# A change to a kernel

A Trainium2 kernel in Tile. Each change is traced through the code before it is run; then its result is given, and at the end why.

## The inputs

From the reference program:

~~~python
kernel_name = 'mk_sandwich_d1_jaxref_r4_80e32a'
_drawn_inputs = setup_inputs
def setup_inputs(seed: int=0):
    np.random.seed(seed)
    _w = jnp.asarray
    def _L0_attn_setup():
        import jax, jax.numpy as jnp
        import numpy as np
        EPS = 1e-06
        def _l2_norm(t):
            inv = 1.0 / jnp.linalg.norm(t, ord=2, axis=-2)
            return t * inv[:, None, :]
        key = jax.random.key(seed)
        ks = jax.random.split(key, 8)
        B, C, D = (16, 512, 256)
        s = 1.0 / np.sqrt(D)
        return {'x': jax.random.normal(ks[0], (B, C, D), dtype=jnp.float32), 'Wq': jax.random.normal(ks[1], (D, D), dtype=jnp.float32) * s, 'bq': jnp.zeros((D,), dtype=jnp.float32), 'Wk': jax.random.normal(ks[2], (D, D), dtype=jnp.float32) * s, 'bk': jnp.zeros((D,), dtype=jnp.float32), 'Wv': jax.random.normal(ks[3], (D, D), dtype=jnp.float32) * s, 'bv': jnp.zeros((D,), dtype=jnp.float32), 'gamma': jax.random.normal(ks[4], (1,), dtype=jnp.float32) * 0.1}
    _L0_attn_in = _L0_attn_setup()
    def _L0_ffn_setup():
        import jax, jax.numpy as jnp
        import numpy as np
        B, S, D, E, H, DO = (4, 512, 256, 8, 1024, 256)
        TOP_K = 2
        LN_EPS = 1e-05
        key = jax.random.key(seed)
        ks = jax.random.split(key, 9)
        s = 0.02
        return {'x': jax.random.normal(ks[0], (B, S, D), dtype=jnp.float32), 'W1': jax.random.normal(ks[1], (E, D, H), dtype=jnp.float32) * s, 'b1': jnp.zeros((E, H), dtype=jnp.float32), 'W2': jax.random.normal(ks[2], (E, H, DO), dtype=jnp.float32) * s, 'b2': jnp.zeros((E, DO), dtype=jnp.float32), 'gate_W': jax.random.normal(ks[3], (D, E), dtype=jnp.float32) * s, 'shared_W': jax.random.normal(ks[4], (D, DO), dtype=jnp.float32) * s, 'shared_b': jnp.zeros((DO,), dtype=jnp.float32), 'gamma': jnp.ones((DO,), dtype=jnp.float32), 'beta': jnp.zeros((DO,), dtype=jnp.float32)}
    _L0_ffn_in = _L0_ffn_setup()
    _d = {'L0_attn_x': _L0_attn_in['x'], 'L0_attn_Wq': _L0_attn_in['Wq'], 'L0_attn_bq': _L0_attn_in['bq'], 'L0_attn_Wk': _L0_attn_in['Wk'], 'L0_attn_bk': _L0_attn_in['bk'], 'L0_attn_Wv': _L0_attn_in['Wv'], 'L0_attn_bv': _L0_attn_in['bv'], 'L0_attn_gamma': _L0_attn_in['gamma'], 'L0_ffn_W1': _L0_ffn_in['W1'], 'L0_ffn_b1': _L0_ffn_in['b1'], 'L0_ffn_W2': _L0_ffn_in['W2'], 'L0_ffn_b2': _L0_ffn_in['b2'], 'L0_ffn_gate_W': _L0_ffn_in['gate_W'], 'L0_ffn_shared_W': _L0_ffn_in['shared_W'], 'L0_ffn_shared_b': _L0_ffn_in['shared_b'], 'L0_ffn_gamma': _L0_ffn_in['gamma'], 'L0_ffn_beta': _L0_ffn_in['beta']}
    _x0 = _d['L0_attn_x']
    _d['L0_attn_x'] = jax.random.normal(jax.random.fold_in(jax.random.key(seed), 1), (8, 512, 256), dtype=_x0.dtype)
    del _x0
    return _d
def setup_inputs(seed=0):
    import zlib
    import numpy as np
    out = dict(_drawn_inputs(seed))
    spreads = {'L0_attn_bq': (0.0, 2.0),
     'L0_attn_bk': (0.0, 2.0),
     'L0_attn_bv': (0.0, 2.0),
     'L0_ffn_b1': (0.0, 0.1),
     'L0_ffn_b2': (0.0, 0.1),
     'L0_ffn_shared_b': (0.0, 0.1),
     'L0_ffn_gamma': (1.0, 0.2),
     'L0_ffn_beta': (0.0, 0.1)}
    factors = {'L0_attn_Wq': 34.271, 'L0_attn_Wk': 33.859, 'L0_attn_Wv': 36.575}
    for name, (base, spread) in spreads.items():
        noise = np.random.default_rng([zlib.crc32(name.encode()), seed]).standard_normal(out[name].shape)
        drawn = base * np.exp(spread * noise) if base else spread * noise
        out[name] = jnp.asarray(drawn.astype(out[name].dtype))
    for name, factor in factors.items():
        out[name] = (out[name] * factor).astype(out[name].dtype)
    return out
~~~

## The kernel

This version passes the check below. Parts that the changes do not touch are left out, as marked.

~~~python
from contextlib import ExitStack
import concourse.bass as bass
import concourse.tile as tile
from concourse import mybir
from concourse.masks import make_identity
from concourse._compat import with_exitstack
F32 = mybir.dt.float32
AF = mybir.ActivationFunctionType
ALU = mybir.AluOpType
AX = mybir.AxisListType
PSUM = bass.MemoryType.PSUM
@with_exitstack
def kernel_body(
    ctx: ExitStack,
    tc: tile.TileContext,
    x: bass.AP,
    Wq: bass.AP,
    bq: bass.AP,
    Wk: bass.AP,
    bk: bass.AP,
    Wv: bass.AP,
    bv: bass.AP,
# ... lines 23 to 33 left out
):
    nc = tc.nc
    P = 128
    I32 = mybir.dt.int32
    U32 = mybir.dt.uint32
    B, C, D = x.shape
    E, _, H = W1.shape
    NT = C // P
    ND = D // P
    NH = H // P
    LN_EPS = 1e-5
    ATT_EPS = 1e-6
    CAP = 8 * P
    MORE = 3
    MOST = E - 1
    SLOTS = E * CAP + MOST * P
    CS = 2 * P
    CT = CS // P
    FIRST = [P] * 4 + [2 * P] * (E - 4)
    EARLY = [1] * 4 + [2] * (E - 4)
    SPLIT = 2
    HELD = 6 * P
    SHORT = E - 2
    CLOSE = 2
    NW1, NW2 = 3, 2
    BIG = 1.0e6
    DX = D + E + 1
    const = ctx.enter_context(tc.tile_pool(name="const", bufs=1))
    act = ctx.enter_context(tc.tile_pool(name="act", bufs=1))
    small = ctx.enter_context(tc.tile_pool(name="small", bufs=4))
    dram = ctx.enter_context(tc.tile_pool(name="dram", bufs=1, space=bass.MemoryType.DRAM))
    ps_2 = ctx.enter_context(tc.tile_pool(name="ps_2", bufs=2, space=PSUM))
    ps_1 = ctx.enter_context(tc.tile_pool(name="ps_1", bufs=4, space=PSUM))
    def pair(name):
        return ps_2.tile([P, 2, 512], F32, tag="p2", name=name)
    def bank(name):
        return ps_1.tile([P, 2, D], F32, tag="p1", name=name)
    def unordered(ins, group, keep=()):
        after(ins, keep)
        tc.declare_no_dep(ins.ins, group=group, keep=list(keep), reason="rows of their own")
        tc.add_to_no_dep_group(group, ins.ins)
    def after(ins, others):
        for o in others:
            tc.add_manual_dep(
                ins.ins, o.name,
                mybir.DependencyInfo(
                    mybir.DependencyClass.Sync, mybir.DependencyReason.DATA
                ),
                reason="rows",
            )
    turns = {"on": False, "last": None, "dmas": [], "move": None}
    def behind(ins, name):
        tc.add_manual_dep(
            ins.ins, name,
            mybir.DependencyInfo(
                mybir.DependencyClass.NoSync, mybir.DependencyReason.SCHED_ONLY
            ),
            reason="order",
        )
    def in_turn(ins, dma=False):
        if not turns["on"]:
            return ins
        for name in [turns["last"]] if dma or not turns["dmas"] else turns["dmas"]:
            if name:
                behind(ins, name)
        if dma:
            turns["dmas"] = [*turns["dmas"], ins.ins.name]
        else:
            turns["last"], turns["dmas"] = ins.ins.name, []
        return ins
    def move(dst, src):
        ins = nc.sync.dma_start(dst, src)
        if turns["on"]:
            next_move(ins)
        return ins
    def next_move(ins):
        if turns["move"]:
            behind(ins, turns["move"])
        turns["move"] = ins.ins.name
    xs = dram.tile([SLOTS, DX], F32, name="xs")
    acc_d = dram.tile([B * C + CS, D], F32, name="acc_d")
    x1_d = dram.tile([B * C, D], F32, name="x1_d")
    comb_d = dram.tile([B * C, E], F32, name="comb_d")
    shift_d = dram.tile([B * C, 1], F32, name="shift_d")
    x_tiles = {}
    XB = 5
    XN = 7
    def load_x(b):
        t = act.tile([P, NT, D], F32, tag="x", name=f"x_{b}", bufs=XB)
        move(t, x[b].rearrange("(p t) d -> p t d", t=NT))
        x_tiles[b] = t
    def rows_of(d, b):
        return d[b * C : (b + 1) * C, :].rearrange("(p t) d -> p t d", t=NT)
    load_x(0)
    NK = 2 * ND
    wn = const.tile([P, NK, D + 1], F32, name="wn")
# ... lines 130 to 132 left out
    NR = rows + 3 * ND
    col_stage = act.tile([NR, P], F32, tag="h", name="col_in", bufs=10)
# ... lines 135 to 139 left out
    NV = D + 2
    wvx = const.tile([P, ND, NV], F32, name="wvx")
    move(wvx[:, :, 0:D], Wv.rearrange("(c p) i -> p c i", p=P))
    bqb = const.tile([P, D], F32, name="bqb")
    move(bqb, bq.partition_broadcast(P))
    bkb = const.tile([P, D], F32, name="bkb")
    move(bkb, bk.partition_broadcast(P))
    gam = const.tile([P, 1], F32, name="gam")
    move(gam, attn_gamma.partition_broadcast(P))
    wsg = const.tile([P, ND, D + E], F32, name="wsg")
    move(wsg[:, :, 0:D], shared_W.rearrange("(c p) d -> p c d", p=P))
    move(wsg[:, :, D : D + E], gate_W.rearrange("(c p) e -> p c e", p=P))
    bsh = const.tile([P, D], F32, name="bsh")
# ... lines 153 to 156 left out
    pad = act.tile([P, CT, DX], F32, tag="xr", name="pad", bufs=4)
    nc.vector.memset(pad, 0.0)
    move(acc_d[B * C :, :].rearrange("(p t) d -> p t d", p=P), pad[:, :, 0:D])
    nc.gpsimd.iota(
        pad[:, :, DX - 1].bitcast(I32), pattern=[[1, CT]], base=B * C, channel_multiplier=CT
    )
    for e in range(E):
        move(
            xs[e * CAP : (e + 1) * CAP, :].rearrange("(j p t) d -> p j (t d)", p=P, t=CT),
            pad.rearrange("p t d -> p (t d)").unsqueeze(1).to_broadcast([P, CAP // CS, CT * DX]),
        )
    move(
# ... lines 169 to 172 left out
    def load_w(e, which=(1, 2), name=""):
        v = ids[e - E] if e >= E else e
        def of(w):
            return w[bass.ds(v, 1)] if e >= E else w[v : v + 1]
        if 1 in which:
            w1[e] = act.tile([P, ND, H], F32, tag="w1", name=f"w1_{name}{e}", bufs=NW1)
            move(w1[e], of(W1).rearrange("o (c p) h -> p (o c) h", p=P))
        if 2 in which:
            w2[e] = act.tile([P, NH, D], F32, tag="w2", name=f"w2_{name}{e}", bufs=NW2)
            move(w2[e], of(W2).rearrange("o (c p) d -> p (o c) d", p=P))
            b2b[e] = act.tile([P, D], F32, tag="b2", name=f"b2_{name}{e}", bufs=4)
            move(b2b[e], of(b2).rearrange("o d -> (o d)").partition_broadcast(P))
    for e in range(NW1):
        load_w(e, (1, 2) if e < NW2 else (1,))
    fgam = const.tile([P, D], F32, name="fgam")
    move(fgam, ffn_gamma.partition_broadcast(P))
    fbet = const.tile([P, D], F32, name="fbet")
    move(fbet, ffn_beta.partition_broadcast(P))
    identd = const.tile([P, ND, D], F32, name="identd")
# ... lines 192 to 195 left out
    ones = const.tile([P, P], F32, name="ones")
    nc.gpsimd.memset(ones, 1.0)
    mhalf = const.tile([P, NT], F32, name="mhalf")
    nc.scalar.mul(mhalf, ones[:, 0:NT], -0.5)
    before = const.tile([P, P], F32, name="before")
# ... lines 201 to 206 left out
    expert = const.tile([P, E], F32, name="expert")
# ... lines 208 to 211 left out
    token = const.tile([P, B, NT], I32, name="token")
    nc.gpsimd.iota(token, pattern=[[C, B], [1, NT]], base=0, channel_multiplier=NT)
    def room(b, e):
        if b <= 2:
            return 2 * CS
        if b <= 4 and e >= SPLIT:
            return HELD
        if b <= 5 and e >= SHORT:
            return HELD + P
        if b < B - 1:
            return CAP
        return CAP + P
    groups = [2, 4, 5, B - 2]
    limit = const.tile([P, len(groups), E], F32, name="limit")
# ... lines 226 to 229 left out
    beyond = const.tile([P, E], F32, name="beyond")
    nc.vector.tensor_scalar_add(beyond, full, float(P))
    need = const.tile([P, 3, NT + E], F32, name="need")
    nc.vector.memset(need, 0.0)
    upto = const.tile([P, E], F32, name="upto")
    away = const.tile([P, E], F32, name="away")
# ... lines 236 to 238 left out
    floors = const.tile([P, 2, E], F32, name="floors")
    for s in range(2):
        for e in range(E):
            nc.gpsimd.memset(
                floors[:, s, e : e + 1], float(e * CAP + (FIRST[e] if EARLY[e] <= s + 1 else 0))
            )
    base = const.tile([P, B * NT + 1, E], F32, name="base")
    nc.vector.memset(base[:, 0, :], 0.0)
    nc.vector.tensor_scalar_mul(base[0:1, 0, :], expert[0:1, :], float(CAP))
    wT = const.tile([P, ND, 2 * D], F32, name="wT")
    cols = const.tile([P, NR], F32, name="cols")
    bkq = cols[:, rows : rows + NK]
    nc.gpsimd.memset(wvx[:, :, D], 1.0)
    cb = const.tile([P, NK], F32, name="cb")
    cb2 = const.tile([P, NK], F32, name="cb2")
    wvs = const.tile([P, NV], F32, name="wvs")
    def turn_weights():
        pt = pair("pw")
        for i in range(ND):
            for o in range(NK):
                nc.tensor.transpose(
                    pt[:, i, o * P : (o + 1) * P], wn[:, o, i * P : (i + 1) * P], ident
                )
            nc.scalar.copy(wT[:, i, :], pt[:, i, :])
    def turn_biases():
        pt = bank("p_cols")
        nc.tensor.transpose(pt[:, 0, 0:NR], col_stage, ident[0:NR, 0:NR])
        nc.vector.tensor_copy(cols, pt[:, 0, 0:NR])
        nc.vector.tensor_scalar_mul(wn[:, :, D], bkq, 2.0)
        nc.vector.tensor_copy(wvx[:, :, D + 1], cols[:, rows + NK : NR])
        nc.vector.tensor_scalar_mul(cb, bkq, float(C))
        nc.vector.tensor_tensor(cb2, cb, bkq, ALU.mult)
    def sum_weights():
        pt = pair("p_wvs")
        for c in range(ND):
            nc.tensor.matmul(
                pt[:, 0, 0:NV], ones, wvx[:, c, :], start=(c == 0), stop=(c == ND - 1)
            )
        nc.vector.tensor_copy(wvs, pt[:, 0, 0:NV])
    def rsqrt(src, n, name, eps):
        rs = small.tile([P, NT], F32, tag="rs", name=f"rs_{name}", bufs=6)
        in_turn(nc.gpsimd.tensor_scalar(rs[:, 0:n], src, eps, None, ALU.add))
        in_turn(nc.gpsimd.tensor_tensor(rs[:, 0:n], rs[:, 0:n], mhalf[:, 0:n], ALU.pow))
        return rs
    def ln_stats(srcs, name, eps=LN_EPS, sh=None):
        n = len(srcs)
        st = small.tile([P, NT, 6], F32, tag="st", name=f"st_{name}", bufs=3)
        mv = small.tile([P, NT, 2], F32, tag="mv", name=f"mv_{name}", bufs=3)
# ... lines 287 to 291 left out
        if sh is None:
            sh = small.tile([P, NT], F32, tag="sh", name=f"sh_{name}", bufs=4)
# ... lines 294 to 296 left out
    def ln_apply(dst, src, stats, t):
        rs, sh = stats[0:2]
        nc.scalar.activation(
            dst, src, AF.Identity, scale=rs[:, t : t + 1], bias=sh[:, t : t + 1]
        )
    def transposes(src, name):
        pts = []
        for i in range(ND):
            pt = bank(f"pt_{name}_{i}").rearrange("p c n -> p (c n)")
            for t in range(src.shape[1]):
                nc.tensor.transpose(
                    pt[:, t * P : (t + 1) * P], src[:, t, i * P : (i + 1) * P], ident
                )
            pts.append(pt[:, 0 : src.shape[1] * P])
        return pts
    def transposed(dst, src, name, on_scalar=False):
        pts = transposes(src, name)
        if on_scalar:
            nc.scalar.copy(dst[:, 0, :], pts[0])
        else:
            nc.vector.tensor_copy(dst[:, 0, :], pts[0])
        nc.scalar.copy(dst[:, 1, :], pts[1])
    def mid(name):
        return act.tile([P, ND, NV], F32, tag="mid", name=name, bufs=10)
    scatters, fills, combs = [], {}, []
    shifts = const.tile([P, B, NT], F32, name="shifts")
    def front(b):
# ... lines 324 to 327 left out
        row = act.tile([P, NT, DX], F32, tag="xn", name=f"xn_{b}", bufs=XN)
        xn = row[:, :, 0:D]
        for t in range(NT):
            if b == 0:
# ... lines 332 to 334 left out
                )
            else:
                ln_apply(xn[:, t, :], xt[:, t, :], stats, t)
        yield "C"
        gs = mid(f"gs_{b}")
        xT = act.tile([P, ND, C], F32, tag="xT", name=f"xT_{b}", bufs=4)
# ... lines 341 to 359 left out
        sq = small.tile([P, NK], F32, tag="sq", name=f"sq_{b}")
        pus = []
        puk = pair(f"puk_{b}")
        for o in range(NK):
            if o < ND:
                pu = puk[:, o, 0 : D + 1]
            else:
                pu = bank(f"puq_{b}_{o}").rearrange("p c n -> p (c n)")[:, 0 : D + 1]
            for i in range(ND):
# ... lines 369 to 375 left out
        ks = small.tile([P, NK], F32, tag="ks", name=f"ks_{b}")
        nc.vector.tensor_tensor(ks[:, 0:ND], puk[:, :, D], cb[:, 0:ND], ALU.add)
        for o in range(NK):
# ... lines 379 to 382 left out
            junk = act.tile([P, D + 1], F32, tag="junk", name=f"junk_{b}_{o}", bufs=1)
# ... lines 384 to 387 left out
        inv = small.tile([P, NK], F32, tag="inv", name=f"inv_{b}")
# ... lines 389 to 427 left out
        tl = small.tile([P, ND], F32, tag="tl", name=f"tl_{b}")
# ... lines 429 to 457 left out
        pbb = act.tile([P, D], F32, tag="pbb", name=f"pbb_{b}", bufs=2)
        nc.scalar.copy(pbb, pb)
        yield "C"
        for h in range(2):
# ... lines 462 to 469 left out
            nc.vector.tensor_tensor(
                xn[:, 2 * h : 2 * h + 2, :], py,
                pbb.unsqueeze(1).to_broadcast([P, 2, D]), ALU.add,
            )
        yield "A"
# ... lines 475 to 488 left out
        xT = act.tile([P, ND, C], F32, tag="xT", name=f"xfT_{b}", bufs=4)
        transposed(xT, xn, f"f{b}")
        yield "C"
        acc = act.tile([P, NT, D], F32, tag="acc", name=f"acc_{b}", bufs=4)
        lg = small.tile([P, NT, E], F32, tag="lg", name=f"lg_{b}")
# ... lines 494 to 512 left out
        top = small.tile([P, NT, 8], F32, tag="top", name=f"top_{b}")
        ti = small.tile([P, NT, 8], U32, tag="ti", name=f"ti_{b}")
# ... lines 515 to 518 left out
        th = small.tile([P, NT], F32, tag="th", name=f"th_{b}")
# ... lines 520 to 522 left out
        tif = small.tile([P, NT, 2], F32, tag="tif", name=f"tif_{b}")
        nc.vector.tensor_copy(tif, ti[:, :, 0:2])
        oh = small.tile(shape, F32, tag="oh", name=f"oh_{b}")
# ... lines 526 to 531 left out
        both = small.tile([P, NT, E], F32, tag="both", name=f"both_{b}")
# ... lines 533 to 537 left out
        pp = bank(f"pp_{b}")[:, 0, 0 : NT * E].rearrange("p (t e) -> p t e", t=NT)
        nc.tensor.matmul(pp, before, both, start=True, stop=False)
        nc.tensor.matmul(pp, ones, base[:, b * NT : (b + 1) * NT, :], start=False, stop=True)
        if b == B - 1:
            pn = bank("pn")[:, 0, 0:E]
            nc.tensor.matmul(pn, ones, base[:, B * NT, :], start=True, stop=True)
        yield "A"
        wb = small.tile([P, NT, E], F32, tag="wb", name=f"wb_{b}")
        in_turn(nc.gpsimd.tensor_tensor(wb, oh[:, :, 0, :], oh[:, :, 1, :], ALU.subtract))
        in_turn(nc.gpsimd.tensor_tensor(
            wb, wb, th.unsqueeze(2).to_broadcast([P, NT, E]), ALU.mult
        ))
        in_turn(nc.gpsimd.tensor_tensor(row[:, :, D : D + E], wb, both, ALU.add))
        in_turn(nc.gpsimd.tensor_copy(row[:, :, DX - 1].bitcast(I32), token[:, b, :]))
        combs.append((b, row))
        shape3 = [P, NT, E]
        over = small.tile(shape3, F32, tag="over", name=f"over_{b}")
        pos = small.tile(shape3, F32, tag="pos", name=f"pos_{b}")
        lim = limit[:, [b <= g for g in [*groups[:-1], B]].index(True), :]
        nc.vector.tensor_tensor(
            over, pp, lim.unsqueeze(1).to_broadcast(shape3), ALU.is_ge
        )
        if b > 1:
            under = small.tile(shape3, F32, tag="under", name=f"under_{b}")
            nc.vector.tensor_tensor(
                under, pp, floors[:, min(b, 3) - 2, :].unsqueeze(1).to_broadcast(shape3),
                ALU.is_lt,
            )
        if b < B - 1:
            if b > 1:
                nc.vector.tensor_tensor(over, over, under, ALU.add)
            nc.vector.scalar_tensor_tensor(pos, over, BIG, pp, ALU.mult, ALU.add)
        else:
            for s, (src, back_by) in enumerate(((None, 0), (0, 1), (1, 2), (2, 4))):
                dst = need[:, s, NT:] if s < 3 else upto
                if src is None:
                    nc.vector.tensor_tensor(dst, pn, full, ALU.is_gt)
                else:
                    nc.vector.tensor_tensor(
                        dst, need[:, src, NT:], need[:, src, NT - back_by : NT + E - back_by],
                        ALU.add,
                    )
            shift = small.tile([P, E], F32, tag="shift", name="shift", bufs=1)
            nc.vector.scalar_tensor_tensor(shift, upto, float(P), away, ALU.mult, ALU.add)
            nc.vector.tensor_tensor(
                over, over, shift.unsqueeze(1).to_broadcast(shape3), ALU.mult
            )
            nc.vector.scalar_tensor_tensor(over, under, BIG, over, ALU.mult, ALU.add)
            nc.vector.tensor_tensor(pos, over, pp, ALU.add)
            far = small.tile(shape3, F32, tag="under", name="far")
            nc.vector.tensor_tensor(
                far, pp, beyond.unsqueeze(1).to_broadcast(shape3), ALU.is_ge
            )
            nc.vector.scalar_tensor_tensor(pos, far, BIG, pos, ALU.mult, ALU.add)
        cmb = small.tile(shape, F32, tag="cmb", name=f"cmb_{b}")
        nc.vector.tensor_tensor(
            cmb, oh, pos.unsqueeze(2).to_broadcast(shape), ALU.mult
        )
        slf = small.tile([P, NT, 2], F32, tag="slf", name=f"slf_{b}")
        nc.vector.tensor_reduce(slf, cmb, AX.X, ALU.add)
        slot = small.tile([P, NT, 2], I32, tag="slot", name=f"slot_{b}")
        nc.vector.tensor_copy(slot, slf)
        yield "=S"
        for t in range(NT):
            if t > 0 and (t == NT // 2 or 1 < b < B - 1):
                yield "S"
            for j in range(2):
                ins = in_turn(nc.gpsimd.indirect_dma_start(
                    out=xs[:, :],
                    out_offset=bass.IndirectOffsetOnAxis(ap=slot[:, t, j : j + 1], axis=0),
                    in_=row[:, t, :],
                    in_offset=None,
                    bounds_check=SLOTS - 1,
                    oob_is_err=False,
                ), dma=True)
                unordered(ins, "scatter")
                scatters.append((b, ins.ins))
    jobs = [(e, 0, FIRST[e]) for e in range(E)]
    for e in range(E):
        jobs += [(e, s, CS) for s in (FIRST[e],) if s < CS] + [(e, CS, 2 * CS)]
    for e in range(E):
        jobs += [(e, s, s + CS) for s in range(2 * CS, HELD if e >= SPLIT else CAP, CS)]
        if e >= SHORT:
            jobs.append((e, HELD, HELD + P))
    jobs += [(e, HELD + P if e >= SHORT else HELD, CAP) for e in range(SPLIT, E)]
    jobs += [(E + m, CAP, CAP + P) for m in range(MORE)]
    n_jobs = len(jobs)
    xrs, rTs, adds, ends, numbers, closing = {}, {}, [], {}, [], []
    def sources(k):
        e, s0, s1 = jobs[k]
        return range(EARLY[e] + 1 if e < E and s0 < FIRST[e] else B)
    def fetch(k):
        if k >= len(jobs) or k in xrs:
            return
        e, s0, s1 = jobs[k]
        nt = (s1 - s0) // P
        assert all(b in scattered for b in sources(k))
        xrs[k] = act.tile([P, CT, DX], F32, tag="xr", name=f"xr_{k}", bufs=4)[:, 0:nt, :]
        r0 = e * CAP + s0 if e < E else E * CAP + (e - E) * P
        ld = move(xrs[k], xs[r0 : r0 + s1 - s0, :].rearrange("(p t) d -> p t d", t=nt))
        unordered(ld, "scatter", [ins for b, ins in scatters if b in sources(k)])
    def turn(k):
        if k >= len(jobs):
            return
        e, s0, s1 = jobs[k]
        rTs[k] = act.tile([P, ND, CS], F32, tag="rT", name=f"rT_{k}", bufs=2)[:, :, 0 : s1 - s0]
        transposed(rTs[k], xrs[k][:, :, 0:D], f"r{k}", k >= n_jobs - 4)
    def add_rows(k, t, y, done):
        ins = in_turn(nc.gpsimd.indirect_dma_start(
            out=acc_d[:, :],
            out_offset=bass.IndirectOffsetOnAxis(
                ap=xrs[k][:, t, DX - 1 : DX].bitcast(I32), axis=0
            ),
            in_=y,
            in_offset=None,
            bounds_check=B * C + CS - 1,
            oob_is_err=True,
            compute_op=ALU.add,
        ), dma=True)
        unordered(ins, "acc", done)
        return ins
    def routed(k):
        e, s0, s1 = jobs[k]
        nt = (s1 - s0) // P
        cs = nt * P
        rT = rTs[k]
        hs = []
        for c in range(NH):
            if c % (2 * D // cs) == 0:
                phs = bank(f"ph_{k}_{c}").rearrange("p c n -> p (c n)")
            ph = phs[:, c * cs % (2 * D) : c * cs % (2 * D) + cs]
            for i in range(ND):
                nc.tensor.matmul(
                    ph, w1[e][:, i, c * P : (c + 1) * P], rT[:, i, :],
                    start=(i == 0), stop=(i == ND - 1),
                )
            ht = act.tile([P, CS], F32, tag="h", name=f"h_{k}_{c}", bufs=10)[:, 0:cs]
            nc.scalar.activation(
                ht, ph, AF.Gelu, bias=(
                    cols[:, e * NH + c : e * NH + c + 1] if e < E else b1m[:, e - E, c : c + 1]
                )
            )
            hs.append(ht)
            if c % 4 == 3:
                yield
        y = act.tile([P, CT, D], F32, tag="y", name=f"y_{k}", bufs=2)[:, 0:nt, :]
        done, mine = adds[-1] if adds else [], []
        for b in fills:
            if b in sources(k):
                done = [*done, fills[b]]
        if e >= E:
            all_w = small.tile([P, E], F32, tag="all_w", name=f"all_w_{k}", bufs=1)
            nc.vector.tensor_tensor(all_w, xrs[k][:, 0, D : D + E], whose[:, e - E, :], ALU.mult)
            one_w = small.tile([P, 1], F32, tag="one_w", name=f"one_w_{k}", bufs=2)
            nc.vector.tensor_reduce(one_w, all_w, AX.X, ALU.add)
        if n_jobs - CLOSE <= k < n_jobs:
            tok = small.tile([P, 1], F32, tag="tok", name=f"tok_{k}", bufs=1)
            nc.vector.tensor_copy(tok, xrs[k][:, 0, DX - 1 : DX].bitcast(I32))
            pick = act.tile([P, NT, P], F32, tag="xT", name=f"pick_{k}", bufs=4)
            nc.vector.tensor_scalar(pick, numbers[0], tok, one_w, ALU.is_equal, ALU.mult)
            closing.append((k, y[:, 0, :], one_w, pick))
        for t in range(nt):
            if t == max(nt - 2, 0):
                turn(k + 1)
            po = pair(f"po_{k}_{t}")[:, 0, 0:D]
            for c in range(NH):
                nc.tensor.matmul(
                    po, hs[c][:, t * P : (t + 1) * P], w2[e][:, c, :],
                    start=(c == 0), stop=(c == NH - 1),
                )
            nc.vector.tensor_tensor(y[:, t, :], po, b2b[e], ALU.add)
            if n_jobs - CLOSE <= k < n_jobs:
                yield
                continue
            nc.vector.tensor_scalar_mul(
                y[:, t, :], y[:, t, :], xrs[k][:, t, D + e : D + e + 1] if e < E else one_w
            )
            ins = add_rows(k, t, y[:, t, :], done)
            mine.append(ins.ins)
            if t == nt - 1:
                adds.append(mine)
                ends[e, s1] = len(adds)
            yield
    def finish_rows(tiles, xts, shift, name, on_pool):
        n = len(tiles)
        st = small.tile([P, NT, 6], F32, tag="st", name=f"st_d{name}", bufs=3)
        mv = small.tile([P, NT, 2], F32, tag="mvd", name=f"mv_d{name}", bufs=3)
        for t in range(n):
            nc.vector.bn_stats(st[:, t, :], tiles[t])
        for t in range(n):
            nc.vector.bn_aggr(mv[:, t, :], st[:, t, :])
        rs = rsqrt(mv[:, 0:n, 1], n, f"d{name}", 4.0 * LN_EPS)
        yield
        for t in range(n):
            nc.vector.scalar_tensor_tensor(
                tiles[t], tiles[t], mv[:, t, 0:1], fgam, ALU.subtract, ALU.mult
            )
        for t in range(n):
            nc.vector.scalar_tensor_tensor(
                tiles[t], tiles[t], rs[:, t : t + 1], fbet, ALU.mult, ALU.add
            )
        yield
        rs, sh, _ = ln_stats(tiles, f"e{name}")
        in_turn(nc.gpsimd.tensor_tensor(sh[:, 0:n], sh[:, 0:n], shift, ALU.add))
        yield
        for t in range(n):
            if on_pool:
                in_turn(nc.gpsimd.tensor_scalar(
                    tiles[t], tiles[t], rs[:, t : t + 1], sh[:, t : t + 1], ALU.mult, ALU.add
                ))
                in_turn(nc.gpsimd.tensor_tensor(xts[t], xts[t], tiles[t], ALU.add))
            else:
                ln_apply(tiles[t], tiles[t], (rs, sh), t)
                nc.vector.tensor_tensor(xts[t], xts[t], tiles[t], ALU.add)
    def back(b, in_order=True):
        acc = act.tile([P, NT, D], F32, tag="acc", name=f"accb_{b}", bufs=4)
        last = max(n for (e, s1), n in ends.items() if s1 <= room(b, e))
        if not in_order:
            last = len(adds)
        ld = move(acc, rows_of(acc_d, b))
        unordered(ld, "acc", [fills[b], *adds[last - 1]])
        xt = act.tile([P, NT, D], F32, tag="x", name=f"xb_{b}", bufs=XB)
        move(xt, rows_of(x1_d, b))
        yield
        if b < B - 1 or not in_order:
            yield from finish_rows(
                [acc[:, t, :] for t in range(NT)], [xt[:, t, :] for t in range(NT)],
                shifts[:, b, :], f"{b}", True,
            )
            move(out[b].rearrange("(p t) d -> p t d", t=NT), xt)
        else:
            yield from close(acc, xt)
    def close(acc, xt):
        b = B - 1
        for t in range(NT):
            in_turn(nc.gpsimd.tensor_scalar(
                xt[:, t, :], xt[:, t, :], shifts[:, b, t : t + 1], None, ALU.add
            ))
        yield
        fin = pair("fin")
        for h in range(2):
            nc.tensor.matmul(
                fin[:, h, :], ident,
                acc[:, 2 * h : 2 * h + 2, :].rearrange("p t d -> p (t d)"),
                start=True, stop=False,
            )
        fin = fin.rearrange("p h (t d) -> p (h t) d", d=D)
        for n in range(CLOSE):
            _, y, _, pick = closing[n]
            for t in range(NT):
                nc.tensor.matmul(
                    fin[:, t, :], pick[:, t, :], y, start=False,
                    stop=(n == CLOSE - 1 and t % 2 == 1),
                )
            if n == CLOSE - 2:
                yield
        halves = [range(h * NT // 2, (h + 1) * NT // 2) for h in range(2)]
        def stats(src, h, name, eps):
            ts = halves[h]
            n = len(ts)
            st = small.tile([P, NT, 6], F32, tag="st", name=f"st_{name}", bufs=3)
            mv = small.tile([P, NT, 2], F32, tag="mvd", name=f"mv_{name}", bufs=3)
            for m, t in enumerate(ts):
                nc.vector.bn_stats(st[:, m, :], src[:, t, :])
            for m in range(n):
                nc.vector.bn_aggr(mv[:, m, :], st[:, m, :])
            return mv, rsqrt(mv[:, 0:n, 1], n, name, eps)
        parts = [stats(fin, h, f"dz{h}", 4.0 * LN_EPS) for h in range(2)]
        for h, (mv, rs) in enumerate(parts):
            for m, t in enumerate(halves[h]):
                nc.vector.scalar_tensor_tensor(
                    acc[:, t, :], fin[:, t, :], mv[:, m, 0:1], fgam, ALU.subtract, ALU.mult
                )
            for m, t in enumerate(halves[h]):
                nc.vector.scalar_tensor_tensor(
                    acc[:, t, :], acc[:, t, :], rs[:, m : m + 1], fbet, ALU.mult, ALU.add
                )
        parts = [stats(acc, h, f"ez{h}", LN_EPS) for h in range(2)]
        for h, (mv, rs) in enumerate(parts):
            for m, t in enumerate(halves[h]):
                nc.vector.tensor_scalar(
                    acc[:, t, :], acc[:, t, :], mv[:, m, 0:1], rs[:, m : m + 1],
                    ALU.subtract, ALU.mult,
                )
            t0, t1 = halves[h][0], halves[h][-1] + 1
            if h == 0:
                in_turn(nc.gpsimd.tensor_tensor(
                    xt[:, t0:t1, :], xt[:, t0:t1, :], acc[:, t0:t1, :], ALU.add
                ))
            else:
                nc.vector.tensor_tensor(
                    xt[:, t0:t1, :], xt[:, t0:t1, :], acc[:, t0:t1, :], ALU.add
                )
            move(
                out[b].rearrange("(p t) d -> p t d", t=NT)[:, t0:t1, :], xt[:, t0:t1, :]
            )
    U = 256
    NU = U // P
    steps_i = const.tile([P, 1], I32, name="steps_i")
    ids_i = const.tile([P, MOST], I32, name="ids_i")
    whose = const.tile([P, MOST, E], F32, name="whose")
    b1m = const.tile([P, MOST, NH], F32, name="b1m")
    rest_i = const.tile([P, 1], I32, name="rest_i")
    def biases_of(m):
        b1e = small.tile([P, NH, E], F32, tag="b1e", name=f"b1e_{m}", bufs=1)
        nc.vector.tensor_tensor(
            b1e, cols[:, 0:rows].rearrange("p (e c) -> p c e", e=E),
            whose[:, m, :].unsqueeze(1).to_broadcast([P, NH, E]), ALU.mult,
        )
        nc.vector.tensor_reduce(b1m[:, m, :], b1e, AX.X, ALU.add)
    def check_room():
        G = len(groups)
        pcnt = bank("p_cnt")[:, 0, 0 : (G + 3) * E].rearrange("p (s e) -> p s e", e=E)
        for s, b in enumerate([*groups, 1, 2, B - 1]):
            nc.tensor.matmul(
                pcnt[:, s, :], ones, base[:, (b + 1) * NT, :], start=True, stop=True
            )
        past = const.tile([P, G + 2, E], F32, name="past")
        nc.vector.tensor_tensor(past[:, 0:G, :], pcnt[:, 0:G, :], limit, ALU.is_gt)
        nc.vector.tensor_tensor(past[:, G:, :], pcnt[:, G : G + 2, :], floors, ALU.is_lt)
        most = const.tile([P, 2], F32, name="most")
        nc.vector.tensor_reduce(most[:, 0:1], past, AX.XY, ALU.max)
        late = const.tile([P, E], F32, name="late")
# ... lines 861 to 864 left out
        rest_f = const.tile([P, 1], F32, name="rest_f")
# ... lines 866 to 870 left out
        steps_f = const.tile([P, 1], F32, name="steps_f")
# ... lines 872 to 885 left out
        idm = const.tile(shape, F32, name="idm")
        nc.vector.tensor_tensor(
            idm, whose, expert.unsqueeze(1).to_broadcast(shape), ALU.mult
        )
        ids_f = const.tile([P, MOST], F32, name="ids_f")
        nc.vector.tensor_reduce(ids_f, idm, AX.X, ALU.add)
        nc.vector.tensor_copy(ids_i, ids_f)
        for m in range(MORE):
            biases_of(m)
    order = ctx.enter_context(ExitStack())
    order.enter_context(tc.manual_schedule(
        engines={
            mybir.EngineType.PE, mybir.EngineType.DVE, mybir.EngineType.Activation,
        }
    ))
    starts = {0: 0, 2: 1, 4: 2, 6: 3, 9: 4, 12: 5, 16: 6, 20: 7}
    fronts, rnd, scattered, counts = {}, 0, set(), []
    def keep_combs():
        for b, row in combs:
            move(rows_of(comb_d, b), row[:, :, D : D + E])
        combs.clear()
    def front_round():
        nonlocal rnd
        if rnd in starts:
            b = starts[rnd]
            if b >= XN:
                keep_combs()
            f = front(b)
            fronts[b] = [next(f), f]
        now = {kind: [b for b in sorted(fronts) if fronts[b][0] == kind] for kind in "EACSP"}
        def step(b):
            kind = next(fronts[b][1], None)
            if kind is None:
                del fronts[b]
                scattered.add(b)
            elif kind[0] == "=":
                fronts[b][0] = kind[1]
                now[kind[1]].append(b)
            else:
                fronts[b][0] = kind
        for b in now["E"]:
            step(b)
        while now["A"] or now["C"]:
            for kind in "AC":
                if now[kind]:
                    step(now[kind].pop(0))
        for b in now["S"]:
            step(b)
        for b in now["P"]:
            step(b)
        rnd += 1
        if rnd > max(starts) and not fronts:
            keep_combs()
            check_room()
    front_round()
    turn_weights()
    front_round()
    front_round()
    turn_biases()
    sum_weights()
    while not set(sources(0)) <= scattered:
        front_round()
    for k in range(3):
        fetch(k)
    for _ in range(2):
        front_round()
    turn(0)
    front_round()
    def number_tokens():
        t = act.tile([P, NT, P], F32, tag="xT", name="numbers", bufs=4)
        in_turn(nc.gpsimd.iota(
            t, pattern=[[1, NT], [NT, P]], base=(B - 1) * C, channel_multiplier=0,
            allow_small_or_imprecise_dtypes=True,
        ))
        numbers.append(t)
    lasts = {b: back(b) for b in range(B)}
    def last_steps(*bs):
        for b in bs:
            if b in lasts and next(lasts[b], True) is not None:
                del lasts[b]
    plan = {}
    index = {j: k for k, j in enumerate(jobs)}
    def at(k, piece, b):
        plan.setdefault((k, piece), []).append(b)
    third = index[SPLIT, HELD, CAP]
    def pieces_from(k0):
        return [
            (k, n) for k in range(k0, len(jobs)) for n in range(2 + (jobs[k][2] - jobs[k][1]) // P)
        ]
    under = pieces_from(index[0, 2 * CS, HELD])
    for b in range(3):
        for n in range(5):
            at(*under[12 * b + 2 * n], b)
    under = pieces_from(third)
    for b in (3, 4):
        for n in range(5):
            at(*under[8 * (b - 3) + 2 * n], b)
    under = pieces_from(index[SHORT, HELD + P, CAP])
    for b, ns in ((5, (1, 3, 4, 6, 7)), (6, (7, 9, 10, 11, 12)), (B - 1, (9, 11, 13))):
        for n in ns:
            at(*under[n], b)
    work = 0
    visits = [j[0] for k, j in enumerate(jobs) if k == 0 or jobs[k - 1][0] != j[0]]
    for k, (e, s0, s1) in enumerate(jobs):
        if k == third:
            number_tokens()
            for src, most in ((steps_i, B * C // U), (rest_i, MOST - MORE)):
                loads, (n,) = nc.values_load_multi_w_load_instructions(
                    src[0:1, 0:1], min_val=0, max_val=most,
                    skip_runtime_bounds_check_because="it is a number of steps, or zero",
                )
                counts.append(n)
                for ins in loads:
                    if ins.ins.engine == mybir.EngineType.Pool:
                        in_turn(ins)
                    if ins.ins.engine == mybir.EngineType.SP:
                        next_move(ins)
            loads, ids[:] = nc.values_load_multi_w_load_instructions(
                ids_i[0:1, :], engines=(mybir.EngineType.SP,), min_val=0, max_val=E - 1,
                skip_runtime_bounds_check_because="they are experts",
            )
            for ins in loads:
                next_move(ins)
        for n, _ in enumerate(routed(k)):
            work += s1 - s0 if n < 2 else 2 * P
            while fronts and work >= 256:
                work -= 256
                front_round()
            last_steps(*plan.get((k, n), []))
        ready = k + 3 < len(jobs) and set(sources(k + 3)) <= scattered
        if ready:
            fetch(k + 3)
        if k + 1 < len(jobs) and jobs[k + 1][0] != e:
            visits.pop(0)
            for n, w in ((NW1, 1), (NW2, 2)):
                if len(visits) >= n:
                    load_w(visits[n - 1], (w,))
        if k + 3 < len(jobs) and not ready:
            while not set(sources(k + 3)) <= scattered:
                front_round()
            fetch(k + 3)
    while lasts:
        last_steps(*list(lasts))
    order.close()
    turns['on'] = False
    n_steps, n_rest = counts
    with tc.If(n_rest > 0, preferred_fallthrough_block=False):
        for k, y, one_w, _ in []:
            nc.vector.tensor_scalar_mul(y, y, one_w)
            adds.append([add_rows(k, 0, y, adds[-1]).ins])
        jobs += [(E + m, CAP, CAP + P) for m in range(MORE, MOST)]
        for k in range(n_jobs, len(jobs)):
            biases_of(jobs[k][0] - E)
            load_w(jobs[k][0])
            fetch(k)
            if k == n_jobs:
                turn(k)
            fetch(k + 1)
            for _ in routed(k):
                pass
        for _ in back(B - 1, in_order=False):
            pass
    out_flat = out.rearrange("b c d -> (b c) d")
    with tc.If(n_steps > 0, preferred_fallthrough_block=False):
        with tc.For_i(0, n_steps, 1) as u:
            xt = act.tile([P, NU, D], F32, tag="x", name="dx", bufs=XB)
            nc.sync.dma_start(
                xt, x1_d[bass.ds(u * -U + (B * C - U), U), :].rearrange("(p t) d -> p t d", t=NU)
            )
            comb = small.tile([P, NU, E], F32, tag="wd", name="dcomb")
            nc.sync.dma_start(
                comb, comb_d[bass.ds(u * -U + (B * C - U), U), :].rearrange("(p t) e -> p t e", t=NU)
            )
            shift = small.tile([P, NU], F32, tag="sd", name="dshift")
            nc.sync.dma_start(
                shift, shift_d[bass.ds(u * -U + (B * C - U), U), :].rearrange("(p t) o -> p (t o)", t=NU)
            )
            xn = act.tile([P, NU, D], F32, tag="xn", name="dxn", bufs=XN)
            stats = ln_stats([xt[:, t, :] for t in range(NU)], "dc")
            for t in range(NU):
                ln_apply(xn[:, t, :], xt[:, t, :], stats, t)
            xT = act.tile([P, ND, U], F32, tag="xT", name="dxT", bufs=4)
            transposed(xT, xn, "d")
            acc = act.tile([P, NU, D], F32, tag="y", name="dacc", bufs=2)
            for t in range(NU):
                ps = bank(f"dpsh_{t}")[:, 0, :]
                for i in range(ND):
                    nc.tensor.matmul(
                        ps, xT[:, i, t * P : (t + 1) * P], wsg[:, i, 0:D],
                        start=(i == 0), stop=(i == ND - 1),
                    )
                nc.vector.tensor_tensor(acc[:, t, :], ps, bsh, ALU.add)
            nc.scalar.activation(acc, acc, AF.Gelu)
            for e in range(E):
                load_w(e, name="d")
                hs = []
                for c in range(NH):
                    ph = bank(f"dph_{e}_{c}")[:, 0, :]
                    for i in range(ND):
                        nc.tensor.matmul(
                            ph[:, 0:U], w1[e][:, i, c * P : (c + 1) * P], xT[:, i, :],
                            start=(i == 0), stop=(i == ND - 1),
                        )
                    ht = act.tile([P, U], F32, tag="h", name=f"dh_{e}_{c}", bufs=10)
                    nc.scalar.activation(
                        ht, ph[:, 0:U], AF.Gelu, bias=cols[:, e * NH + c : e * NH + c + 1]
                    )
                    hs.append(ht)
                for t in range(NU):
                    po = pair(f"dpo_{e}_{t}")[:, 0, 0:D]
                    for c in range(NH):
                        nc.tensor.matmul(
                            po, hs[c][:, t * P : (t + 1) * P], w2[e][:, c, :],
                            start=(c == 0), stop=(c == NH - 1),
                        )
                    yd = act.tile([P, D], F32, tag="pbb", name=f"dy_{e}_{t}", bufs=2)
                    nc.vector.tensor_tensor(yd, po, b2b[e], ALU.add)
                    nc.vector.scalar_tensor_tensor(
                        acc[:, t, :], yd, comb[:, t, e : e + 1], acc[:, t, :], ALU.mult, ALU.add
                    )
            for _ in finish_rows(
                [acc[:, t, :] for t in range(NU)], [xt[:, t, :] for t in range(NU)],
                shift, "dd", True,
            ):
                pass
            nc.sync.dma_start(
                out_flat[bass.ds(u * -U + (B * C - U), U), :].rearrange("(p t) d -> p t d", t=NU), xt
            )
_INS = [
    "L0_attn_x", "L0_attn_Wq", "L0_attn_bq", "L0_attn_Wk", "L0_attn_bk", "L0_attn_Wv", "L0_attn_bv",
    "L0_attn_gamma", "L0_ffn_W1", "L0_ffn_b1", "L0_ffn_W2", "L0_ffn_b2", "L0_ffn_gate_W",
    "L0_ffn_shared_W", "L0_ffn_shared_b", "L0_ffn_gamma", "L0_ffn_beta",
]
_OUTS = [((8, 512, 256), "float32")]
def kernel(**inputs):
    import numpy as _np
    import concourse.bacc as _bacc
    import concourse.tile as _tile
    from concourse import mybir as _mybir
    from concourse.bass_utils import run_bass_kernel_spmd as _run
    nc = _bacc.Bacc("TRN2", target_bir_lowering=False, num_devices=1)
    arrays, args = {}, []
    for name in _INS:
        a = _np.ascontiguousarray(inputs[name])
        arrays[f"in_{name}_dram"] = a
        args.append(nc.dram_tensor(f"in_{name}_dram", a.shape, _mybir.dt.from_np(a.dtype), kind="ExternalInput").ap())
    for i, (shape, dtype) in enumerate(_OUTS):
        dt = _mybir.dt.from_np(_np.dtype(dtype))
        args.append(nc.dram_tensor(f"out_{i}_dram", shape, dt, kind="ExternalOutput").ap())
    with _tile.TileContext(nc) as tc:
        kernel_body(tc, *args)
    r = _run(nc, [arrays], core_ids=[0])
    got = tuple(r.results[0][f"out_{i}_dram"] for i in range(len(_OUTS)))
    return got[0]
~~~

## The check

Each version is built for the chip and then run in the instruction-level simulator with its race detector on. The run must end, and the outputs must be finite and agree with the reference within bounds. A version can fail by a data race, a semaphore race, a deadlock, NaN or inf, wrong values, a read of memory that it has not written, or a refusal by the build. The simulator fills memory that was never written with NaN and refuses most reads of bytes that still belong to an earlier tile. Tile gives a tile its slot at its first write; tiles of one tag take their slots in the order in which the code first writes them, while other ready work may be reordered; a deadlock over slots is found when the kernel is built.

## Change 1, to the kernel above

~~~diff
--- before.py
+++ after.py
@@ -680,7 +680,11 @@
             hs.append(ht)
             if c % 4 == 3:
                 yield
-        y = act.tile([P, CT, D], F32, tag="y", name=f"y_{k}", bufs=2)[:, 0:nt, :]
+        last = n_jobs - CLOSE <= k < n_jobs
+        if last:
+            y = act.tile([P, 1, D], F32, tag="pbb", name=f"y_{k}", bufs=2)
+        else:
+            y = act.tile([P, CT, D], F32, tag="y", name=f"y_{k}", bufs=2)[:, 0:nt, :]
         done, mine = adds[-1] if adds else [], []
         for b in fills:
             if b in sources(k):
@@ -688,9 +692,11 @@
         if e >= E:
             all_w = small.tile([P, E], F32, tag="all_w", name=f"all_w_{k}", bufs=1)
             nc.vector.tensor_tensor(all_w, xrs[k][:, 0, D : D + E], whose[:, e - E, :], ALU.mult)
-            one_w = small.tile([P, 1], F32, tag="one_w", name=f"one_w_{k}", bufs=2)
+            one_w = small.tile(
+                [P, 1], F32, tag="last_w" if last else "one_w", name=f"one_w_{k}", bufs=2
+            )
             nc.vector.tensor_reduce(one_w, all_w, AX.X, ALU.add)
-        if n_jobs - CLOSE <= k < n_jobs:
+        if last:
             tok = small.tile([P, 1], F32, tag="tok", name=f"tok_{k}", bufs=1)
             nc.vector.tensor_copy(tok, xrs[k][:, 0, DX - 1 : DX].bitcast(I32))
             pick = act.tile([P, NT, P], F32, tag="xT", name=f"pick_{k}", bufs=4)
@@ -706,7 +712,7 @@
                     start=(c == 0), stop=(c == NH - 1),
                 )
             nc.vector.tensor_tensor(y[:, t, :], po, b2b[e], ALU.add)
-            if n_jobs - CLOSE <= k < n_jobs:
+            if last:
                 yield
                 continue
             nc.vector.tensor_scalar_mul(
@@ -1030,7 +1036,7 @@
     turns['on'] = False
     n_steps, n_rest = counts
     with tc.If(n_rest > 0, preferred_fallthrough_block=False):
-        for k, y, one_w, _ in []:
+        for k, y, one_w, _ in closing:
             nc.vector.tensor_scalar_mul(y, y, one_w)
             adds.append([add_rows(k, 0, y, adds[-1]).ins])
         jobs += [(E + m, CAP, CAP + P) for m in range(MORE, MOST)]
~~~

### Trace

1. The hunks in order.
- Hunk 1: new local `last = n_jobs - CLOSE <= k < n_jobs` in `routed`. For those jobs `y` becomes a `[P, 1, D]` tile under tag `pbb` (2 slots) instead of `[P, CT, D]` under tag `y`.
- Hunk 2: `one_w` of those jobs goes to a new tag `last_w` (2 slots) in pool `small`. The `closing` guard is now `if last:`.
- Hunk 3: the guard before `yield; continue` is now `if last:`.
- Hunk 4: inside `tc.If(n_rest > 0)`, the loop over `[]` becomes a loop over `closing`. It emits a VectorE scaling of `y` and an indirect accumulate per entry, and appends to `adds`.

2. Which jobs are `last`? The list ends with `jobs += [(E + m, CAP, CAP + P) for m in range(MORE)]`, which gives three entries with e = 8, 9, 10. With CLOSE = 2 the flag holds at k = n_jobs-2 and n_jobs-1 (e = 9 and 10). The job with e = 8 keeps the old tags. Jobs appended later have k >= n_jobs, so `last` is false there because `n_jobs` was fixed at 16 lines after the list was built, before the append. The generator evaluates `last` as its own local, and `back` has a separate local of that name. The rewritten guards are the same expression, so hunk 3 leaves control flow unchanged.

3. Shapes. For these jobs s1 - s0 = P, so nt = 1 and t runs over 0 only. `y[:, t, :]` and `y[:, 0, :]` are `[128, 256]` views of `[P, 1, D]`. The bytes per partition are 256 × 4 = 1024, equal to `pbb`'s `[P, D]`, so the tag does not grow. `one_w` is bound because e >= E for both. `last_w` adds two tiles of 4 bytes before padding; that growth is too small for a sum.

4. Who else owns the `pbb` slots? `pbb_{b}` for b = 0..7 is written by `nc.scalar.copy(pbb, pb)` and read by the `tensor_tensor(xn..., pbb.unsqueeze(1)...)` adds. The other user is `dy_{e}_{t}` in the last `For_i`. Written order is pbb_0 .. pbb_7, then y_{n_jobs-2}, y_{n_jobs-1}, then the dy tiles.
Could a front still write `pbb` after the closing `y`? `fetch` asserts `all(b in scattered for b in sources(k))`, and for e >= E `sources` is range(8). A front joins `scattered` only when its generator ends, after its `pbb` adds are issued. So all eight precede both closing tiles in code. y_{n_jobs-2} takes the slot left by pbb_6 and y_{n_jobs-1} that of pbb_7, both waiting only on long-issued VectorE reads. No cycle arises from this.

5. Who writes the new `y` bytes before they are read? `nc.vector.tensor_tensor(y[:, t, :], po, b2b[e], ALU.add)` fills the full 256 columns on 128 partitions. Its PSUM input is one (`po`); `b2b` is SBUF. The first reader is `nc.tensor.matmul(fin[:, t, :], pick[:, t, :], y, ...)` in `close`, through the view stored in `closing`. The view belongs to the same tile, so the dependency is tracked as before. `b2b` and `po` are untouched by the diff.

6. Does the `y` tag lose something? It has 2 slots; the closing jobs no longer take any. The job with e = 8 then holds one until its accumulating DMA has read it. The next takers are jobs k >= n_jobs in the If, and `dacc` later. Fewer takers cannot lengthen a wait there.

7. `last_w`: two tiles in two slots, each written by `tensor_reduce(one_w, all_w, AX.X, ALU.add)`, read by the `pick` `tensor_scalar`, then by the new scaling. No third tile takes the tag. Under `one_w`, the jobs in the If take two slots freely. The later `one_w` of n_jobs.. no longer has to wait on a closing read.

8. The new loop: are its operands still alive? It reads `y` (pbb), `one_w` (last_w) and `xrs[k][:, 0, DX - 1 : DX]`. Tag `xr` has 4 slots. The last fetch before the If is k = n_jobs-1, since `fetch(k + 3)` is guarded by `k + 3 < len(jobs)`. The If's own `fetch(n_jobs)` comes after the loop in code and takes the slot of n_jobs-4; `fetch(n_jobs+1)` that of n_jobs-3; only `fetch(n_jobs+2)` takes a closing slot. That one is issued after the loop's reads, so nothing holds a tile that a needed earlier instruction waits for.

9. Legality. `tensor_scalar_mul(y, y, one_w)` is SBUF to SBUF with a `[P, 1]` scalar, legal on VectorE. `add_rows` is called with t = 0 and `[P, D]`, the form job e = 8 already issues. The accumulate is issued from `nc.gpsimd`; the Trainium skill's DMA page ties per-element accumulate to SWDGE, which this satisfies. `in_turn` returns early since `turns['on']` is False.

10. Ordering of the accumulates. The same page warns that an accumulate beside another access of the same bytes loses writes unless the earlier semaphore is waited for. First trip: `adds[-1]` is job e = 8's list, and `after` adds a Sync dependency on it. Second trip: `adds[-1]` is the list just appended, so it waits for the first. The first `routed` in the If takes `done = adds[-1]`, the second closing add, plus the fills. `back(B - 1, in_order=False)` uses `last = len(adds)` and keeps the final list. The chain is unbroken.

11. Is the earlier `rows_of(acc_d, B - 1)` load raced by the new accumulate, as both sit in group `acc`? The scaling writes `y`, which PE reads in `close`; that write waits for those matmuls. PE issues them after the `ident` matmuls over `acc`, which wait for the load, and matmuls complete in order. The accumulate waits for the scaling. The load has landed by then. In `close` the unscaled `y` is used with `one_w` inside `pick`, so scaling only after it is also numerically consistent.

12. Does a skipped If break later slot waits? `pbb` is next taken by `dy` in the second If, after a DMA read inside the first. Tag `y` has the same shape already: `y_k` read by a DMA inside the If, then `dacc`. The new part is that the tile is first written outside the If. Tiles enter it by tracked accesses, and the closing readers before it are ordinary.

13. Is the If entered on the checked inputs? `n_rest` comes from `rest_i`, computed in lines of `check_room` that are left out. Had it been positive for the version that passes, the loop over `[]` would have dropped the closing jobs' rows from the rebuilt batch B-1. So the body most likely is skipped, and if it is entered, steps 8 to 11 show the new contributions being added once, in order.

14. Weighing. No fault was found on the main path or the conditional one. The riskiest new access is the scaling of a `pbb` tile inside the If, closed by `closing.append((k, y[:, 0, :], one_w, pick))` keeping the same tracked tile, with no `pbb` taker before the If. A small remainder stays with how the builder handles an outer tile last read inside an If. The forecast is a pass.

Verdict before the run: it passes the check (chance of passing: 88 in 100).

### Result

The version passed the check.

## Why change 1 passed

A near version deadlocked:

~~~text
DeadlockException: Deadlock detected!
Tile one_w_41_6083 (needed by I-6084, InstTensorReduce from kernel.py::695) is waiting for a slot of tag 'one_w' of pool 'small' (bufs=2); all of that tag's slots are held by one_w_39_5847, one_w_40_5944.
Tile all_w_42_6152 (needed by I-6153, InstTensorTensor from kernel.py::693) is waiting for a slot of tag 'all_w' of pool 'small' (bufs=1); all of that tag's slots are held by all_w_41_6081.
Tile xr_43_6115 (needed by I-6116, InstDMACopy from kernel.py::105) is waiting for a slot of tag 'xr' of pool 'act' (bufs=4); all of that tag's slots are held by xr_39_5598, xr_40_5683, xr_41_6035, xr_42_6044.
[cut]
~~~

From that version to this one:

~~~diff
--- before.py
+++ after.py
@@ -681,5 +681,6 @@
             if c % 4 == 3:
                 yield
-        if n_jobs - CLOSE <= k < n_jobs:
+        last = n_jobs - CLOSE <= k < n_jobs
+        if last:
             y = act.tile([P, 1, D], F32, tag="pbb", name=f"y_{k}", bufs=2)
         else:
@@ -692,7 +693,9 @@
             all_w = small.tile([P, E], F32, tag="all_w", name=f"all_w_{k}", bufs=1)
             nc.vector.tensor_tensor(all_w, xrs[k][:, 0, D : D + E], whose[:, e - E, :], ALU.mult)
-            one_w = small.tile([P, 1], F32, tag="one_w", name=f"one_w_{k}", bufs=2)
+            one_w = small.tile(
+                [P, 1], F32, tag="last_w" if last else "one_w", name=f"one_w_{k}", bufs=2
+            )
             nc.vector.tensor_reduce(one_w, all_w, AX.X, ALU.add)
-        if n_jobs - CLOSE <= k < n_jobs:
+        if last:
             tok = small.tile([P, 1], F32, tag="tok", name=f"tok_{k}", bufs=1)
             nc.vector.tensor_copy(tok, xrs[k][:, 0, DX - 1 : DX].bitcast(I32))
@@ -710,5 +713,5 @@
                 )
             nc.vector.tensor_tensor(y[:, t, :], po, b2b[e], ALU.add)
-            if n_jobs - CLOSE <= k < n_jobs:
+            if last:
                 yield
                 continue
~~~

The place most easily broken is the slot count for tiles born before `with tc.If(n_rest > 0, ...)` and read inside it. The loop `for k, y, one_w, _ in closing:` now does this to `y`, `one_w` and `xrs[k]` of jobs 39 and 40 (`n_jobs` is 41).

The near version already kept `y` in `pbb`, but put `one_w` under the two-slot tag `one_w`. The block then needs `one_w_41`, and the message names its holders: `one_w_39_5847, one_w_40_5944`. The scalings that read them stand earlier in the block, yet the slots are not handed on. The likely rule, inferred from the message, is that an outer tile read inside an If keeps its slot throughout that block. The other two waits follow: `all_w_41_6081` awaits the blocked reduce, and `xr_41_6035` and `xr_42_6044` await jobs 41 and 42.

`tag="last_w" if last else "one_w"` gives the two outer tiles their own two slots, so jobs 41 to 44 share `one_w`. `pbb` has no taker inside that If. `xr` has four slots: two remain for the block's jobs even if 39 and 40 hold theirs.

On a chip. No chip run of this version is shown, and a pass in the simulator leaves that open.

The trace in hindsight. Step 7 decided it with "No third tile takes the tag", and step 4 showed that `pbb` has no later taker before the `dy` tiles. Step 7 missed the stake: it says the later `one_w` "no longer has to wait on a closing read", but under the shared tag that wait was a deadlock.

Step 8 is likely false at "only `fetch(n_jobs+2)` takes a closing slot": the message shows `xr_43_6115` waiting while `xr_39_5598` and `xr_40_5683` still hold theirs, so a slot of job 41 or 42 must serve it.

Step 2 is wrong at "16 lines after the list was built": `n_jobs = len(jobs)` is the line right after the last `jobs +=` before it; the step's conclusion stands. Step 13 inferred "the body most likely is skipped" from the pass of the earlier version, since the lines that set `rest_i` are left out. The result settles the build doubt left in step 14; it does not show whether the If's arithmetic was executed.

To carry over. When a change makes a Tile If read tiles created before it, count those tiles as holding their slots for the whole block, and check that each of their tags still has enough other slots for the tiles of that tag that are live at once inside.
